# A change to a kernel

A Trainium2 kernel in Tile for eight cores. Each change is traced through the code before it is run; then its result is given, and at the end why.

## The inputs

From the reference program:

~~~python
kernel_name = 'mk_seq_preln_d1_jaxref_r8_c1e600'
_drawn_inputs = setup_float32
def setup_float32(seed: int=0):
    np.random.seed(seed)
    _w = jnp.asarray
    def _L0_attn_setup():
        import jax, jax.numpy as jnp
        import numpy as np
        import math
        N_HEADS = 16
        def _rope_tables(seq_len, head_dim):
            pos = jnp.arange(seq_len, dtype=jnp.float32)
            freqs = jnp.exp(jnp.arange(0, head_dim, 2, dtype=jnp.float32) * (-math.log(10000.0) / head_dim))
            angles = pos[:, None] * freqs[None, :]
            cos_emb = jnp.zeros((seq_len, head_dim), jnp.float32).at[:, 0::2].set(jnp.cos(angles))
            sin_emb = jnp.zeros((seq_len, head_dim), jnp.float32).at[:, 1::2].set(jnp.sin(angles))
            return (cos_emb, sin_emb)
        key = jax.random.key(0)
        ks = jax.random.split(key, 5)
        B, S, D = (2, 256, 128)
        scale = 1.0 / math.sqrt(D)
        return {'x': jax.random.normal(ks[0], (B, S, D), jnp.float32), 'Wq': jax.random.normal(ks[1], (D, D), jnp.float32) * scale, 'Wk': jax.random.normal(ks[2], (D, D), jnp.float32) * scale, 'Wv': jax.random.normal(ks[3], (D, D), jnp.float32) * scale, 'Wo': jax.random.normal(ks[4], (D, D), jnp.float32) * scale}
    _L0_attn_in = _L0_attn_setup()
    def _L0_ffn_setup():
        import jax, jax.numpy as jnp
        import numpy as np
        B, S, H, F, E = (4, 256, 128, 512, 8)
        key = jax.random.key(0)
        ks = jax.random.split(key, 8)
        s = 1.0 / np.sqrt(H)
        sf = 1.0 / np.sqrt(F)
        return {'x': jax.random.normal(ks[0], (B, S, H), jnp.float32), 'wr': jax.random.uniform(ks[1], (H, E), jnp.float32, -s, s), 'br': jax.random.uniform(ks[2], (E,), jnp.float32, -s, s), 'w1': jax.random.uniform(ks[3], (E, H, F), jnp.float32, -s, s), 'b1': jax.random.uniform(ks[4], (E, F), jnp.float32, -s, s), 'w2': jax.random.uniform(ks[5], (E, F, H), jnp.float32, -sf, sf), 'b2': jax.random.uniform(ks[6], (E, H), jnp.float32, -sf, sf)}
    _L0_ffn_in = _L0_ffn_setup()
    _d = {'L0_attn_x': _L0_attn_in['x'], 'L0_attn_Wq': _L0_attn_in['Wq'], 'L0_attn_Wk': _L0_attn_in['Wk'], 'L0_attn_Wv': _L0_attn_in['Wv'], 'L0_attn_Wo': _L0_attn_in['Wo'], 'L0_ffn_wr': _L0_ffn_in['wr'], 'L0_ffn_br': _L0_ffn_in['br'], 'L0_ffn_w1': _L0_ffn_in['w1'], 'L0_ffn_b1': _L0_ffn_in['b1'], 'L0_ffn_w2': _L0_ffn_in['w2'], 'L0_ffn_b2': _L0_ffn_in['b2']}
    _x0 = _d['L0_attn_x']
    _d['L0_attn_x'] = jax.random.normal(jax.random.fold_in(jax.random.key(0), 1), (4, 1024, 128), dtype=_x0.dtype)
    del _x0
    return _d
def setup_float32(seed=0):
    import zlib
    import numpy as np
    out = dict(_drawn_inputs(seed))
    spreads = {}
    factors = {'L0_ffn_b1': 3.119}
    for name, (base, spread) in spreads.items():
        noise = np.random.default_rng([zlib.crc32(name.encode()), seed]).standard_normal(out[name].shape)
        drawn = base * np.exp(spread * noise) if base else spread * noise
        out[name] = jnp.asarray(drawn.astype(out[name].dtype))
    for name, factor in factors.items():
        out[name] = (out[name] * factor).astype(out[name].dtype)
    return out
def setup_inputs():
    return {k: jnp.asarray(v).astype(jnp.bfloat16) for k, v in setup_float32(0).items()}
~~~

## The kernel

This version passes the check below.

~~~python
import math
import ml_dtypes
import numpy as np
import concourse.bass as bass
from concourse import mybir
DT = mybir.dt
A = mybir.AluOpType
AF = mybir.ActivationFunctionType
AX = mybir.AxisListType.X
ENG = mybir.EngineType
BF, F32, F16 = DT.bfloat16, DT.float32, DT.float16
S, D, H, HD, E, F = 1024, 128, 16, 8, 8, 512
EPS = 1e-5
NT = 4
P = "L0_attn_"
G = "L0_ffn_"
def input_shard_spec():
    return {P + "x": (("core_a", "core_b"), None, None)}
def _tables():
    pos = np.arange(S, dtype=np.float64)
    fr = np.exp(np.arange(0, HD, 2, dtype=np.float64) * (-math.log(10000.0) / HD))
    ang = pos[:, None] * fr[None, :]
    t = np.zeros((2, 128, 512), np.float64)
    for half in range(2):
        for q in range(NT):
            tok = half * 512 + np.arange(128) * NT + q
            cols = q * 128 + np.arange(128)
            for j in range(4):
                for i in range(4):
                    t[half, 32 * j + 2 * i, cols] = np.cos(ang[tok, i])
                    t[half, 32 * j + 2 * i + 1, cols] = -np.sin(ang[tok, i])
                t[half, 32 * j + 8, cols] = 1.0
    sel = np.zeros((128, 512), np.float32)
    for h in range(H):
        g, j = divmod(h, 4)
        for r in range(8):
            sel[h * 8 + 2 * (r // 2), g * 128 + 32 * j + r] = 1.0
    ident = np.eye(128, dtype=np.float32)
    cb = np.concatenate([sel, ident], 1).astype(ml_dtypes.bfloat16)
    bcol = np.zeros((128, 1), np.float32)
    for j in range(4):
        bcol[32 * j + 8] = 1.0
    iota = np.tile(np.arange(8, dtype=np.float32)[None], (128, 1))
    cf = np.concatenate([bcol, iota], 1).astype(np.float32)
    return t.astype(np.float16), cb, cf
def kernel(tc, ins, outs):
    nc = tc.nc
    tab_np, cb_np, cf_np = _tables()
    tab_d = nc.inline_tensor(tab_np, name="rope_tab")
    cb_d = nc.inline_tensor(cb_np, name="const_bf")
    cf_d = nc.inline_tensor(cf_np, name="const_f32")
    x_d = ins[P + "x"]
    out = outs[0]
    V = nc.vector
    kp = tc.sbuf_pool(name="keep", bufs=1)
    wp = tc.sbuf_pool(name="work", bufs=2)
    ep = tc.sbuf_pool(name="pexp", bufs=5)
    ppv = tc.psum_pool(name="ppv", bufs=1)
    pms = tc.psum_pool(name="pms", bufs=1)
    with kp as kp, wp as wp, ep as ep, ppv as ppv, pms as pms:
        with tc.manual_schedule(engines={ENG.PE, ENG.Activation, ENG.DVE, ENG.SP}):
            _body(tc, nc, ins, out, x_d, tab_d, cb_d, cf_d, kp, wp, ep, ppv, pms)
def _body(tc, nc, ins, out, x_d, tab_d, cb_d, cf_d, kp, wp, ep, ppv, pms):
    V, T, ACT, PL = nc.vector, nc.tensor, nc.scalar, nc.gpsimd
    psc_cm = tc.psum_pool(name="psc", bufs=2)
    psc = psc_cm.__enter__()
    def view(ap, shape, dt):
        ap = ap[: shape[0], :]
        if dt == BF:
            ap = ap.bitcast(BF)
        ap = ap[:, : int(np.prod(shape[1:]))]
        if len(shape) == 3:
            ap = ap.rearrange("p (a b) -> p a b", b=shape[2])
        return ap
    def ms(shape, dt=F32):
        return view(pms.tile([128, 512], F32, name="ms")[:], shape, dt)
    half = nc.sync.partition_id() % 2
    hs = [half, 1 - half]
    xo = [kp.tile([128, 4, 128], BF, name=f"xo{s}") for s in range(2)]
    tab = [kp.tile([128, 512], F16, name=f"tab{s}") for s in range(2)]
    cb = kp.tile([128, 640], BF, name="cb")
    cf = kp.tile([128, 9], F32, name="cf")
    wq = kp.tile([128, 128], BF, name="wq")
    wk = kp.tile([128, 128], BF, name="wk")
    wv = kp.tile([128, 128], BF, name="wv")
    wo_ = kp.tile([128, 128], BF, name="wo_")
    w1 = kp.tile([128, E, F], BF, name="w1")
    w2 = [kp.tile([128, E, 128], BF, name=f"w2_{c}") for c in range(4)]
    wr = kp.tile([128, E], BF, name="wr")
    br = kp.tile([1, E], BF, name="br")
    b1 = kp.tile([E, F], BF, name="b1")
    b2 = kp.tile([E, 128], BF, name="b2")
    xr = x_d[0].rearrange("(h p q) d -> h p q d", h=2, q=NT)
    sel, ident = cb[:, 0:512], cb[:, 512:640]
    bcol, iota8 = cf[:, 0:1], cf[:, 1:9]
    ACT.dma_start(out=wq[:], in_=ins[P + "Wq"][:, :])
    ACT.dma_start(out=cb[:], in_=cb_d[:, :])
    SP = nc.sync
    SP.dma_start(out=xo[0][:], in_=xr[bass.ds(hs[0], 1)].squeeze(0))
    SP.dma_start(out=wk[:], in_=ins[P + "Wk"][:, :])
    SP.dma_start(out=xo[1][:], in_=xr[bass.ds(hs[1], 1)].squeeze(0))
    SP.dma_start(out=tab[0][:], in_=tab_d[bass.ds(hs[0], 1)].squeeze(0))
    SP.dma_start(out=cf[:], in_=cf_d[:, :])
    SP.dma_start(out=wv[:], in_=ins[P + "Wv"][:, :])
    SP.dma_start(out=tab[1][:], in_=tab_d[bass.ds(hs[1], 1)].squeeze(0))
    SP.dma_start(out=wo_[:], in_=ins[P + "Wo"][:, :])
    SP.dma_start(out=wr[:], in_=ins[G + "wr"][:, :])
    SP.dma_start(out=br[:], in_=ins[G + "br"][:].unsqueeze(0))
    SP.dma_start(out=b1[:], in_=ins[G + "b1"][:, :])
    SP.dma_start(out=b2[:], in_=ins[G + "b2"][:, :])
    SP.dma_start(out=w1[:], in_=ins[G + "w1"][:, :, :].rearrange("e h f -> h e f"))
    w2r = ins[G + "w2"][:, :, :].rearrange("e (c f) h -> c f e h", c=4)
    for c in range(4):
        SP.dma_start(out=w2[c][:], in_=w2r[c])
    epsc = kp.tile([128, 1], F32, name="epsc")
    PL.memset(epsc[:], EPS)
    scr = kp.tile([128, 1], F32, name="scr")
    vsp = [kp.tile([128, 4, H, 9], BF, name=f"vsp{s}") for s in range(2)]
    PL.memset(vsp[0][:], 1.0)
    mhalf = kp.tile([128, 4], F32, name="mhalf")
    PL.memset(mhalf[:], -0.5)
    ones_b = kp.tile([1, 128], BF, name="ones_b")
    PL.memset(ones_b[:], 1.0)
    PL.memset(vsp[1][:], 1.0)
    xnT = [kp.tile([128, 4, 128], BF, name=f"xnT{s}") for s in range(2)]
    ksp = [[kp.tile([128, 512], BF, name=f"ksp{g}{s}") for s in range(2)] for g in range(4)]
    q0 = [kp.tile([128, 128], BF, name=f"q0{g}") for g in range(4)]
    qsp = [None] + [kp.tile([128, 4, 128], BF, name=f"qsp{b}") for b in range(1, 4)]
    wtq = kp.tile([128, 512], BF, name="wtq")
    wtk = kp.tile([128, 512], BF, name="wtk")
    wvT = kp.tile([128, 128], BF, name="wvT")
    woT = kp.tile([128, 128], BF, name="woT")
    ACT.activation(scr[:], epsc[:], AF.Sqrt)
    pw = psc.tile([128, 3, 512], F32, name="sc")
    T.matmul(pw[:, 0, :], lhsT=wq[:], rhs=sel, start=True, stop=True)
    ACT.activation(wtq[:], pw[:, 0, :], AF.Copy)
    pj = psc.tile([128, 3, 512], F32, name="sc")
    T.matmul(pj[:, 0, :], lhsT=wk[:], rhs=sel, start=True, stop=True)
    pre = ppv.tile([128, 512], F32, name="pv")
    def spin0(n, cols):
        for _ in range(n):
            T.matmul(pre[:, 0:cols], lhsT=ident, rhs=sel[:, 0:cols], start=True, stop=True)
    spin0(4, 512)
    class LN:
        pass
    ln = []
    for s in range(2):
        o = LN()
        o.st = kp.tile([128, 4, 6], F32, name=f"st{s}")
        o.m2, o.d2, o.v2, o.rs, o.ve = (kp.tile([128, 4], F32, name=f"{n}{s}") for n in ("m2", "d2", "v2", "rs", "ve"))
        o.xn = [kp.tile([128, 128], BF, name=f"xn{s}{q}") for q in range(4)]
        ln.append(o)
    def bnst(s):
        for q in range(4):
            V.bn_stats(ln[s].st[:, q, :], xo[s][:, q, :])
    def var(s):
        o = ln[s]
        V.tensor_tensor(o.d2[:], o.st[:, :, 1], o.st[:, :, 4], A.subtract)
        V.tensor_tensor(o.v2[:], o.st[:, :, 2], o.st[:, :, 5], A.add)
        V.tensor_tensor(o.d2[:], o.d2[:], o.d2[:], A.mult)
        V.scalar_tensor_tensor(o.v2[:], o.d2[:], 32.0, o.v2[:], A.mult, A.add)
    def mean(s):
        o = ln[s]
        V.tensor_tensor(o.m2[:], o.st[:, :, 1], o.st[:, :, 4], A.add)
        V.tensor_scalar(o.m2[:], o.m2[:], 0.5, None, A.mult)
    def norm(s, q):
        o = ln[s]
        V.tensor_scalar(o.xn[q][:], xo[s][:, q, :], o.m2[:, q : q + 1], o.rs[:, q : q + 1], A.subtract, A.mult)
    bnst(0)
    var(0)
    mean(0)
    ACT.activation(ln[0].ve[:], ln[0].v2[:], AF.Sqrt, scale=1.0 / 128, bias=epsc[:])
    ACT.activation(wtk[:], pj[:, 0, :], AF.Copy)
    ACT.activation(scr[:], epsc[:], AF.Exp)
    def bn1(q):
        V.bn_stats(ln[1].st[:, q, :], xo[1][:, q, :])
    bn1(0)
    V.reciprocal(ln[0].rs[:], ln[0].ve[:])
    pt = ms([128, 4, 128], BF)
    for q in range(4):
        norm(0, q)
        T.transpose(pt[:, q, :], ln[0].xn[q][:], ident)
        spin0(1 if q < 3 else 5, 128)
    bn1(1)
    bn1(2)
    bn1(3)
    V.tensor_copy(xnT[0][:], pt)
    var(1)
    V.tensor_scalar(ln[1].ve[:], ln[1].v2[:], 1.0 / 128, EPS, A.mult, A.add)
    PL.tensor_tensor(ln[1].rs[:], ln[1].ve[:], mhalf[:], A.pow)
    mean(1)
    def kproj(g, s, dst):
        T.matmul(
            dst,
            lhsT=wtk[:, g * 128 : g * 128 + 128],
            rhs=xnT[s][:].rearrange("p q t -> p (q t)"),
            start=True,
            stop=True,
        )
        V.scalar_tensor_tensor(ksp[g][s][:], dst, bcol, tab[s][:], A.add, A.mult)
    def qmm(b, g, dst):
        T.matmul(dst, lhsT=wtq[:, g * 128 : g * 128 + 128], rhs=xnT[0][:, b, :], start=True, stop=True)
    def qblock(b):
        dst = ms([128, 4, 128])
        for g in range(4):
            qmm(b, g, dst[:, g, :])
        V.tensor_tensor(
            qsp[b][:], dst, tab[0][:, b * 128 : b * 128 + 128].unsqueeze(1).to_broadcast([128, 4, 128]), A.mult
        )
    def vproj(s):
        pp = ms([128, 4, 128])
        for q in range(4):
            T.matmul(pp[:, q, :], lhsT=xnT[s][:, q, :], rhs=wvT[:], start=True, stop=True)
        V.tensor_copy(vsp[s][:, :, :, 0:8], pp.rearrange("p q (h r) -> p q h r", r=8))
    def q0rope(g):
        V.tensor_tensor(q0[g][:], pj[:, 2, g * 128 : g * 128 + 128], tab[0][:, 0:128], A.mult)
    def full_ppv():
        return ppv.tile([128, 512], F32, name="pv")
    qmm(0, 0, pj[:, 1, 0:128])
    V.tensor_tensor(q0[0][:], pj[:, 1, 0:128], tab[0][:, 0:128], A.mult)
    kproj(0, 0, pw[:, 0, :])
    for g in range(1, 4):
        qmm(0, g, pj[:, 2, g * 128 : g * 128 + 128])
    q0rope(1)
    kproj(1, 0, full_ppv()[:])
    T.matmul(pj[:, 0, 0:128], lhsT=wv[:], rhs=ident, start=True, stop=True)
    ACT.activation(wvT[:], pj[:, 0, 0:128], AF.Copy)
    for g in range(2, 4):
        q0rope(g)
    def start1():
        for q in range(4):
            norm(1, q)
        kproj(2, 0, ms([128, 512]))
    def start2():
        pt = view(full_ppv()[:], [128, 4, 128], BF)
        for q in range(4):
            T.transpose(pt[:, q, :], ln[1].xn[q][:], ident)
        vproj(0)
        V.tensor_copy(xnT[1][:], pt)
    def wo_t():
        pp = ms([128, 128])
        T.matmul(pp, lhsT=wo_[:], rhs=ident, start=True, stop=True)
        V.tensor_copy(woT[:], pp)
    def qb(b):
        return lambda: qblock(b)
    def kp_(g, s):
        return lambda: kproj(g, s, ms([128, 512]))
    chain = [
        ("M", 0, 1 if f is wo_t else 4, f)
        for f in (
            start1, start2, kp_(3, 0), kp_(0, 1), kp_(1, 1), lambda: vproj(1),
            kp_(2, 1), kp_(3, 1), qb(1), wo_t, qb(2), qb(3),
        )
    ]
    pvt = {}
    ctxq = [kp.tile([128, 128], BF, name=f"ctxq{b}") for b in range(4)]
    def qk(grp, warm=0):
        sc = psc.tile([128, 3, 512], F32, name="sc")
        for _ in range(warm):
            T.matmul(sc[:, 2, :], lhsT=ident, rhs=sel, start=True, stop=True)
        for a in range(4):
            for u, (b, g, m, j) in enumerate(grp):
                q = q0[g][32 * j : 32 * j + 32, :] if b == 0 else qsp[b][32 * j : 32 * j + 32, g, :]
                T.matmul(
                    sc[:, u, a * 128 : a * 128 + 128],
                    lhsT=ksp[g][m][32 * j : 32 * j + 32, a * 128 : a * 128 + 128],
                    rhs=q,
                    start=True,
                    stop=True,
                )
        n = len(grp)
        pe = ep.tile([128, 3, 512], BF, name="pe")
        ACT.activation(pe[:, :n, :], sc[:, :n, :], AF.Exp, scale=1.0 / math.sqrt(HD))
        return pe
    def normctx(b, h0, h1):
        n = h1 - h0
        rc = wp.tile([128, n, 1], F32, name="rc")
        V.reciprocal(rc[:], pvt[b][0][:, h0:h1, 8:9])
        V.tensor_tensor(
            ctxq[b][:, h0 * 8 : h1 * 8].rearrange("p (j r) -> p j r", r=8),
            pvt[b][0][:, h0:h1, 0:8],
            rc[:].to_broadcast([128, n, 8]),
            A.mult,
        )
    def two_runs(full, c0):
        step = 144 - c0
        return full[:, c0 : c0 + 2 * step].rearrange("p (a c) -> p a c", a=2)[:, :, 0:9]
    def pv(unit, pe, u):
        b, g, m, j = unit
        h = 4 * g + j
        first = b not in pvt
        if first:
            full = ppv.tile([128, 512], F32, name="pv")
            pvt[b] = full[:, 0:144].rearrange("p (h r) -> p h r", r=9), full
        for a in range(4):
            T.matmul(
                two_runs(pvt[b][1], 9 * h),
                lhsT=pe[:, u, a * 128 : a * 128 + 128],
                rhs=vsp[m][:, a, h, :].unsqueeze(1).to_broadcast([128, 2, 9]),
                start=first and a == 0,
                stop=m == 1 and a == 3,
                skip_group_check=True,
            )
    x1s = [kp.tile([128, 128], F32, name=f"x1_{b}") for b in range(4)]
    ohs = [kp.tile([128, E], F32, name=f"oh_{b}") for b in range(4)]
    ohTs = [kp.tile([E, 128], BF, name=f"ohT_{b}") for b in range(4)]
    hst = [kp.tile([128, 4, 128], F32, name=f"hst_{b}") for b in range(3)]
    hT = [[kp.tile([128, 2, 128], BF, name=f"hT_{b}{c}") for c in range(2)] for b in range(4)]
    ob = [kp.tile([128, n, 128], BF, name=f"ob{n}{i}") for i, n in enumerate((2, 1, 1))]
    env = {}
    def ctx_t(b, pt):
        T.matmul(pt, lhsT=ctxq[b][:], rhs=ident, start=True, stop=True)
        cT = wp.tile([128, 128], BF, name="cT")
        V.tensor_copy(cT[:], pt)
        env["cT", b] = cT
    def wo(b, py):
        T.matmul(py, lhsT=env["cT", b][:], rhs=woT[:], start=True, stop=True)
        x1 = x1s[b]
        V.tensor_tensor(x1[:], py, xo[0][:, b, :], A.add)
        st2 = wp.tile([128, 6], F32, name="st2")
        mv = wp.tile([128, 2], F32, name="mv")
        V.bn_stats(st2[:], x1[:])
        V.bn_aggr(mv[:], st2[:])
        ve = wp.tile([128, 1], F32, name="ve")
        V.tensor_scalar(ve[:], mv[:, 1:2], EPS, None, A.add)
        r2 = wp.tile([128, 1], F32, name="r2")
        PL.tensor_tensor(r2[:], ve[:], mhalf[:, 0:1], A.pow)
        env["ln", b] = mv, r2
    def ln_post(b):
        mv, r2 = env["ln", b]
        xn2 = wp.tile([128, 128], F32, name="xn2")
        V.tensor_scalar(xn2[:], x1s[b][:], mv[:, 0:1], r2[:], A.subtract, A.mult)
        hi = wp.tile([128, 128], BF, name="hi")
        V.tensor_copy(hi[:], xn2[:])
        lo = wp.tile([128, 128], BF, name="lo")
        V.tensor_tensor(lo[:], xn2[:], hi[:], A.subtract)
        env["hl", b] = hi, lo
    def x_t(b, px, st):
        for i in range(2):
            T.matmul(px[:, i, :], lhsT=env["hl", b][i][:], rhs=ident, start=st, stop=True, skip_group_check=True)
        xT = wp.tile([128, 2, 128], BF, name="xT")
        V.tensor_copy(xT[:], px)
        env["xT", b] = xT
    def router(b, pr, st):
        xT = env["xT", b]
        T.matmul(pr, lhsT=xT[:, 0, :], rhs=wr[:], start=st, stop=False, skip_group_check=True)
        T.matmul(pr, lhsT=xT[:, 1, :], rhs=wr[:], start=False, stop=False, skip_group_check=True)
        T.matmul(pr, lhsT=ones_b[:], rhs=br[:], start=False, stop=True, skip_group_check=True)
        m8 = wp.tile([128, 8], F32, name="m8")
        i8 = wp.tile([128, 8], DT.uint32, name="i8")
        lg = wp.tile([128, E], F32, name="lg")
        V.tensor_copy(lg[:], pr)
        V.max(m8[:], lg[:])
        V.max_index(i8[:], m8[:], lg[:])
        oh = wp.tile([128, E], BF, name="oh")
        V.tensor_scalar(oh[:], iota8, i8[:, 0:1], None, A.is_equal)
        PL.tensor_copy(ohs[b][:], oh[:])
        env["oh", b] = oh
    def oh_t(b, po):
        T.matmul(po, lhsT=env["oh", b][:], rhs=ident, start=True, stop=True)
        V.tensor_copy(ohTs[b][:], po)
    def xm_alloc(b):
        env["xm", b] = [wp.tile([128, 4, 128], BF, name=f"xm{i}") for i in range(2)]
        return env["xm", b]
    def xm_mul(b, i, mask):
        V.tensor_tensor(
            env["xm", b][i][:], mask, env["xT", b][:, 0, :].unsqueeze(1).to_broadcast([128, 4, 128]), A.mult
        )
    def f1mm(b, fc, e, dst):
        if e < E:
            T.matmul(
                dst,
                lhsT=w1[:, e, fc * 128 : fc * 128 + 128],
                rhs=env["xm", b][e // 4][:, e % 4, :],
                start=e == 0,
                stop=False,
            )
        else:
            T.matmul(dst, lhsT=b1[:, fc * 128 : fc * 128 + 128], rhs=ohTs[b][:], start=False, stop=True)
    def masks(b, pm):
        oh = env["oh", b]
        for e in range(E):
            T.transpose(pm[:, e, :], oh[:, e : e + 1].to_broadcast([128, 128]), ident)
        xm_alloc(b)
        for i in range(2):
            xm_mul(b, i, pm[:, 4 * i : 4 * i + 4, :])
    f1 = []
    free = [True]
    def f1_push(b):
        def part(c2, lo, hi):
            def go():
                if lo == 0:
                    env["ph"] = ms([128, 2, 128])
                for k in range(lo, hi):
                    f1mm(b, 2 * c2 + k // 9, k % 9, env["ph"][:, k // 9, :])
                if hi == 18:
                    V.tensor_copy(hst[b][:, 2 * c2 : 2 * c2 + 2, :], env["ph"])
            return go
        for c2 in range(2):
            f1.extend([(k == 2, part(c2, 6 * k, 6 * k + 6)) for k in range(3)])
    def spin(n):
        cur = pvt[max(pvt)][1] if pvt else None
        for _ in range(n):
            if cur is not None:
                T.matmul(
                    cur[:, 144:248], lhsT=ident, rhs=sel[:, 0:104], start=False, stop=False, skip_group_check=True
                )
    def masks_f1(b):
        masks(b, ms([128, 8, 128], BF))
    def oh_f1(b):
        oh_t(b, ms([E, 128]))
        f1_push(b)
    def ffn_chain(b):
        def reg(c0, c1):
            return pvt[b + 1][1][:, c0:c1]
        return [
            ("M", 1, 1, lambda: ctx_t(b, ms([128, 128]))),
            ("M", 1, 1, lambda: wo(b, ms([128, 128]))),
            ("N", 1, 0, lambda: ln_post(b)),
            ("P", 1, 2, lambda: x_t(b, reg(256, 512).rearrange("p (a t) -> p a t", a=2), False)),
            ("P", 1, 0, lambda: router(b, reg(248, 256), False)),
            ("M", 2, 8, lambda: masks_f1(b)),
            ("M", 1, 1, lambda: oh_f1(b)),
        ]
    units = []
    for b in range(4):
        if b == 0:
            order = [(g, m) for m in range(2) for g in range(4)]
        else:
            order = [(g, m) for g in range(4) for m in range(2)]
        units += [(b, g, m, j) for g, m in order for j in range(4)]
    groups = [units[i : i + 3] for i in range(0, len(units), 3)]
    tick = [0]
    def choose():
        tick[0] += 1
        did, n, fns = False, 0, []
        if chain:
            kind, delay, cost, fn = chain[0]
            if tick[0] >= env.get("last", 0) + delay and (kind != "M" or free[0]):
                chain.pop(0)
                fns.append(fn)
                env["last"] = tick[0]
                did = kind == "M"
                n = cost * 128
        if not did and f1:
            free[0], fn = f1.pop(0)
            fns.insert(0, fn)
            n += 683
        return n, fns
    def fill(want=880):
        n, fns = choose()
        spin(-(-(want - n) // 104))
        for fn in fns:
            fn()
    pes = [qk(groups[0])]
    fill()
    pes.append(qk(groups[1], 3))
    fill()
    todo = []
    for i, grp in enumerate(groups):
        if i + 2 < len(groups):
            pes.append(qk(groups[i + 2], 2 if i < 2 else 0))
        todo += [(unit, pes[i], u) for u, unit in enumerate(grp)]
        done = None
        while todo and done is None:
            unit, pe, u = todo.pop(0)
            pv(unit, pe, u)
            if unit[1:] == (3, 1, 3):
                done = unit[0]
        n, fns = choose()
        if i + 2 < len(groups):
            spin(-(-(880 - n) // 104))
        if done is not None:
            normctx(done, 0, 16)
            if done < 3:
                chain += ffn_chain(done)
                env["last"] = tick[0]
        for fn in fns:
            fn()
    print("left", len(f1), len(chain))
    while chain:
        fill(0)
    psc_cm.__exit__(None, None, None)
    with tc.psum_pool(name="pt", bufs=4) as ptl, tc.psum_pool(name="pch", bufs=2) as pch:
        _tail(locals())
def _tail(L):
    class O:
        pass
    o = O()
    o.__dict__.update(L)
    tc, nc, V, T, ACT, PL, SP = o.tc, o.nc, o.V, o.T, o.ACT, o.PL, o.SP
    env, kp, wp, ptl, hT, hst, ohTs, ohs, x1s, ob, w2, b2, ident = (
        o.env, o.kp, o.wp, o.ptl, o.hT, o.hst, o.ohTs, o.ohs, o.x1s, o.ob, o.w2, o.b2, o.ident
    )
    ms = o.ms
    def bank():
        return ptl.tile([128, 512], F32, name="t")[:]
    def cbank(shape, dt=F32):
        return o.view(o.pch.tile([128, 512], F32, name="c")[:], shape, dt)
    def gelu(b, c2, src):
        ACT.activation(hT[b][c2][:], src, AF.Gelu)
    for b in range(2):
        for c2 in range(2):
            gelu(b, c2, hst[b][:, 2 * c2 : 2 * c2 + 2, :])
    def ffn1(b):
        for c2 in range(2):
            ph = cbank([128, 2, 128])
            for c in range(2):
                for e in range(9):
                    o.f1mm(b, 2 * c2 + c, e, ph[:, c, :])
                    if e in (2, 5, 8):
                        yield
            gelu(b, c2, ph)
    pfs = {}
    def select(b, eh):
        pr = wp.tile([128, 4, 128], BF, name=f"prod{eh}")
        pfv = pfs[b][eh].rearrange("p (e h) -> p e h", e=4)
        if eh == 0:
            for e in range(4):
                ACT.activation(pr[:, e, :], pfv[:, e, :], AF.Copy, scale=ohs[b][:, e : e + 1])
        else:
            V.tensor_tensor(pr[:], pfv, ohs[b][:, 4:8].unsqueeze(2).to_broadcast([128, 4, 128]), A.mult)
        env["prod", b, eh] = pr
    def mm2(b):
        pfs[b] = [bank() for _ in range(2)]
        order = [(eh, c) for eh in range(2) for c in range(4)]
        if b == 3:
            order = [(0, 0), (0, 1), (1, 0), (1, 1), (0, 2), (0, 3), (1, 2), (1, 3)]
        for eh, c in order:
            T.matmul(
                pfs[b][eh],
                lhsT=hT[b][c // 2][:, c % 2, :],
                rhs=w2[c][:, 4 * eh : 4 * eh + 4, :].rearrange("p e h -> p (e h)"),
                start=c == 0,
                stop=c == 3,
            )
            if c == 3:
                select(b, eh)
            yield
    def acc2(b):
        po = o.ppv.tile([128, 512], F32, name="pv")[:, 0:128]
        prod = [env["prod", b, eh] for eh in range(2)]
        T.matmul(po, lhsT=ohTs[b][:], rhs=b2[:], start=True, stop=False)
        if b < 3:
            V.tensor_tensor(prod[0][:], prod[0][:], prod[1][:], A.add)
            prod = prod[:1]
        n = 4 * len(prod)
        for e in range(n):
            T.matmul(po, lhsT=ident, rhs=prod[e // 4][:, e % 4, :], start=False, stop=e == n - 1)
        V.tensor_tensor(ob[max(b - 1, 0)][:, b if b < 2 else 0, :], po, x1s[b][:], A.add)
        yield
    def bg():
        while o.f1:
            o.f1.pop(0)[1]()
            yield
        for c2 in range(2):
            gelu(2, c2, hst[2][:, 2 * c2 : 2 * c2 + 2, :])
        yield from mm2(0)
        yield from mm2(1)
        yield from acc2(0)
        yield from mm2(2)
        yield from acc2(1)
    w = bg()
    def more(n):
        for _ in range(n):
            next(w, None)
    more(2)
    o.ctx_t(3, cbank([128, 128]))
    more(2)
    o.wo(3, cbank([128, 128]))
    more(9)
    o.ln_post(3)
    more(1)
    o.x_t(3, cbank([128, 2, 128]), True)
    more(2)
    o.router(3, cbank([128, 8]), True)
    more(4)
    o.masks(3, ms([128, 8, 128], BF))
    more(3)
    o.oh_t(3, cbank([E, 128]))
    for _ in ffn1(3):
        pass
    more(100)
    dst = o.out[:, :, :].flatten().rearrange("(r p q) -> p r q", r=8, p=128)
    ev = [kp.tile([128, 8, n * 128], BF, name=f"ev{i}") for i, n in enumerate((2, 1, 1))]
    def exchange(i):
        n = (2, 1, 1)[i] * 128
        c0 = (0, 256, 384)[i]
        src = ob[i][:].rearrange("p t d -> p (t d)")
        with tc.collective(replica_groups=[list(range(8))], shared_outs=[ev[i][:]], sems=1) as cc:
            (recv,) = cc.sems
            inc = cc.remote_dma_broadcast_einops(ev[i][:], src, remote_sem=recv, repeat="R p f -> S p R f")
            cc.wait_inc(recv, inc if isinstance(inc, int) else 16, acquire=[ev[i][:]])
        SP.dma_start(out=dst[:, :, c0 : c0 + n], in_=ev[i][:])
    exchange(0)
    m3 = mm2(3)
    for _ in range(4):
        next(m3)
    for _ in acc2(2):
        pass
    exchange(1)
    for _ in m3:
        pass
    for _ in acc2(3):
        pass
    exchange(2)
~~~

## The check

Each version is built for the chip and then run in the instruction-level simulator with its race detector on. The run must end, and the outputs must be finite and agree with the reference within bounds. A version can fail by a data race, a semaphore race, a deadlock, NaN or inf, wrong values, a read of memory that it has not written, or a refusal by the build. The simulator fills memory that was never written with NaN and refuses most reads of bytes that still belong to an earlier tile. Tile gives a tile its slot at its first write; tiles of one tag take their slots in the order in which the code first writes them, while other ready work may be reordered; a deadlock over slots is found when the kernel is built.

## Change 1, to the kernel above

~~~diff
--- before.py
+++ after.py
@@ -9,6 +9,7 @@
 AX = mybir.AxisListType.X
 ENG = mybir.EngineType
 BF, F32, F16 = DT.bfloat16, DT.float32, DT.float16
+LIMIT = 0.0
 S, D, H, HD, E, F = 1024, 128, 16, 8, 8, 512
 EPS = 1e-5
 NT = 4
@@ -245,16 +246,96 @@
         return lambda: qblock(b)
     def kp_(g, s):
         return lambda: kproj(g, s, ms([128, 512]))
+    wtg = kp.tile([128, 2, 64], BF, name="wtg")
+    def guard(s):
+        if s == 0:
+            for i, w in enumerate((wtq, wtk)):
+                PL.tensor_copy(
+                    wtg[:, i, :].rearrange("p (h r) -> p h r", r=4),
+                    w[:].rearrange("p (h r) -> p h r", r=32)[:, :, 0:8:2],
+                )
+        dst = ms([128, 512])
+        T.matmul(
+            dst,
+            lhsT=wtg[:].rearrange("p a b -> p (a b)"),
+            rhs=xnT[s][:].rearrange("p q t -> p (q t)"),
+            start=True,
+            stop=True,
+        )
+        V.tensor_reduce(gmax[:, s : s + 1], dst, axis=AX, op=A.max, apply_absolute_value=True)
+    def flag():
+        gm = kp.tile([128, 1], BF, name="gm")
+        gr = kp.tile([1, 128], F32, name="gr")
+        gp = kp.tile([1, 64], F32, name="gp")
+        gb = kp.tile([1, 16], F32, name="gb")
+        g1 = kp.tile([1, 1], F32, name="g1")
+        V.tensor_tensor(gm[:], gmax[:, 0:1], gmax[:, 1:2], A.max)
+        row = ms([1, 128])
+        T.matmul(row, lhsT=gm[:], rhs=ident, start=True, stop=True)
+        V.tensor_copy(gr[:], row)
+        V.tensor_tensor(gp[:], gr[:, 0:64], gr[:, 64:128], A.mult)
+        V.reduce_sum(gb[:], gp[:].rearrange("p (h r) -> p h r", r=4), axis=AX)
+        V.reduce_max(g1[:], gb[:], axis=AX)
+        V.tensor_scalar(unsafe[:], g1[:], LIMIT * math.sqrt(HD), None, A.is_gt)
+    def slow(nlast):
+        nm = len(groups) - nlast
+        V.memset(spread[:], 0.0)
+        for b in range(4):
+            for g in range(4):
+                qa = q0[g][:] if b == 0 else qsp[b][:, g, :]
+                for j in range(4):
+                    r = slice(32 * j, 32 * j + 32)
+                    sc = psc.tile([128, 3, 512], F32, name="sc")
+                    for m in range(2):
+                        T.matmul(sc[:, m, :], lhsT=qa[r, :], rhs=ksp[g][m][r, :], start=True, stop=True)
+                    mx = wp.tile([128, 1], F32, name="mx")
+                    V.reduce_max(mx[:], sc[:, 0:2, :].rearrange("p a b -> p (a b)"), axis=AX)
+                    c = g * 128 + 32 * j + 8
+                    V.tensor_scalar(spread[:, c : c + 1], mx[:], -1.0, None, A.mult)
+                pm = ms([128, 128])
+                T.matmul(pm, lhsT=spread[:, g * 128 : g * 128 + 128], rhs=ident, start=True, stop=True)
+                V.tensor_tensor(qa, qa, pm, A.add)
+        bank = pvt[3]
+        for b in range(4):
+            pvt[b] = bank
+        seen = set()
+        redo = [list(l) for l in f1_done]
+        for i in range(nm):
+            pe = qk(groups[i], pe=pslow[i % 2])
+            for u, unit in enumerate(groups[i]):
+                b = unit[0]
+                pv(unit, pe, u, first=b not in seen)
+                seen.add(b)
+                if unit[1:] == (3, 1, 3):
+                    normctx(b, 0, 16)
+                    steps = [
+                        lambda: ctx_t(b, ms([128, 128])),
+                        lambda: wo(b, ms([128, 128])),
+                        lambda: ln_post(b),
+                        lambda: x_t(b, ms([128, 2, 128]), True),
+                        lambda: router(b, ms([128, E]), True),
+                        lambda: masks(b, ms([128, 8, 128], BF)),
+                        lambda: oh_t(b, ms([E, 128])),
+                    ]
+                    for fn in steps[: len(steps) - (len(chain) if b == 2 else 0)] + redo[b]:
+                        fn()
+        for i in range(nm, len(groups)):
+            qk(groups[i], pe=pes[i])
     chain = [
         ("M", 0, 1 if f is wo_t else 4, f)
         for f in (
             start1, start2, kp_(3, 0), kp_(0, 1), kp_(1, 1), lambda: vproj(1),
             kp_(2, 1), kp_(3, 1), qb(1), wo_t, qb(2), qb(3),
+            lambda: guard(0), lambda: guard(1), flag,
         )
     ]
+    gmax = kp.tile([128, 2], F32, name="gmax")
+    unsafe = kp.tile([1, 1], DT.int32, name="unsafe")
+    spread = kp.tile([128, 512], BF, name="spread")
+    pslow = [kp.tile([128, 3, 512], BF, name=f"pslow{i}") for i in range(2)]
     pvt = {}
     ctxq = [kp.tile([128, 128], BF, name=f"ctxq{b}") for b in range(4)]
-    def qk(grp, warm=0):
+    def qk(grp, warm=0, pe=None):
         sc = psc.tile([128, 3, 512], F32, name="sc")
         for _ in range(warm):
             T.matmul(sc[:, 2, :], lhsT=ident, rhs=sel, start=True, stop=True)
@@ -269,7 +350,8 @@
                     stop=True,
                 )
         n = len(grp)
-        pe = ep.tile([128, 3, 512], BF, name="pe")
+        if pe is None:
+            pe = ep.tile([128, 3, 512], BF, name="pe")
         ACT.activation(pe[:, :n, :], sc[:, :n, :], AF.Exp, scale=1.0 / math.sqrt(HD))
         return pe
     def normctx(b, h0, h1):
@@ -285,11 +367,11 @@
     def two_runs(full, c0):
         step = 144 - c0
         return full[:, c0 : c0 + 2 * step].rearrange("p (a c) -> p a c", a=2)[:, :, 0:9]
-    def pv(unit, pe, u):
+    def pv(unit, pe, u, first=None):
         b, g, m, j = unit
         h = 4 * g + j
-        first = b not in pvt
-        if first:
+        if first is None and b not in pvt:
+            first = True
             full = ppv.tile([128, 512], F32, name="pv")
             pvt[b] = full[:, 0:144].rearrange("p (h r) -> p h r", r=9), full
         for a in range(4):
@@ -297,7 +379,7 @@
                 two_runs(pvt[b][1], 9 * h),
                 lhsT=pe[:, u, a * 128 : a * 128 + 128],
                 rhs=vsp[m][:, a, h, :].unsqueeze(1).to_broadcast([128, 2, 9]),
-                start=first and a == 0,
+                start=bool(first) and a == 0,
                 stop=m == 1 and a == 3,
                 skip_group_check=True,
             )
@@ -308,37 +390,41 @@
     hT = [[kp.tile([128, 2, 128], BF, name=f"hT_{b}{c}") for c in range(2)] for b in range(4)]
     ob = [kp.tile([128, n, 128], BF, name=f"ob{n}{i}") for i, n in enumerate((2, 1, 1))]
     env = {}
+    def held(name, b, shape, dt):
+        if (name, b) not in env:
+            env[name, b] = kp.tile(shape, dt, name=f"{name}_{b}")
+        return env[name, b]
     def ctx_t(b, pt):
         T.matmul(pt, lhsT=ctxq[b][:], rhs=ident, start=True, stop=True)
-        cT = wp.tile([128, 128], BF, name="cT")
+        cT = held("cT", b, [128, 128], BF)
         V.tensor_copy(cT[:], pt)
         env["cT", b] = cT
     def wo(b, py):
         T.matmul(py, lhsT=env["cT", b][:], rhs=woT[:], start=True, stop=True)
         x1 = x1s[b]
         V.tensor_tensor(x1[:], py, xo[0][:, b, :], A.add)
-        st2 = wp.tile([128, 6], F32, name="st2")
-        mv = wp.tile([128, 2], F32, name="mv")
+        st2 = held("st2", b, [128, 6], F32)
+        mv = held("mv", b, [128, 2], F32)
         V.bn_stats(st2[:], x1[:])
         V.bn_aggr(mv[:], st2[:])
-        ve = wp.tile([128, 1], F32, name="ve")
+        ve = held("ve", b, [128, 1], F32)
         V.tensor_scalar(ve[:], mv[:, 1:2], EPS, None, A.add)
-        r2 = wp.tile([128, 1], F32, name="r2")
+        r2 = held("r2", b, [128, 1], F32)
         PL.tensor_tensor(r2[:], ve[:], mhalf[:, 0:1], A.pow)
         env["ln", b] = mv, r2
     def ln_post(b):
         mv, r2 = env["ln", b]
-        xn2 = wp.tile([128, 128], F32, name="xn2")
+        xn2 = held("xn2", b, [128, 128], F32)
         V.tensor_scalar(xn2[:], x1s[b][:], mv[:, 0:1], r2[:], A.subtract, A.mult)
-        hi = wp.tile([128, 128], BF, name="hi")
+        hi = held("hi", b, [128, 128], BF)
         V.tensor_copy(hi[:], xn2[:])
-        lo = wp.tile([128, 128], BF, name="lo")
+        lo = held("lo", b, [128, 128], BF)
         V.tensor_tensor(lo[:], xn2[:], hi[:], A.subtract)
         env["hl", b] = hi, lo
     def x_t(b, px, st):
         for i in range(2):
             T.matmul(px[:, i, :], lhsT=env["hl", b][i][:], rhs=ident, start=st, stop=True, skip_group_check=True)
-        xT = wp.tile([128, 2, 128], BF, name="xT")
+        xT = held("xT", b, [128, 2, 128], BF)
         V.tensor_copy(xT[:], px)
         env["xT", b] = xT
     def router(b, pr, st):
@@ -346,22 +432,21 @@
         T.matmul(pr, lhsT=xT[:, 0, :], rhs=wr[:], start=st, stop=False, skip_group_check=True)
         T.matmul(pr, lhsT=xT[:, 1, :], rhs=wr[:], start=False, stop=False, skip_group_check=True)
         T.matmul(pr, lhsT=ones_b[:], rhs=br[:], start=False, stop=True, skip_group_check=True)
-        m8 = wp.tile([128, 8], F32, name="m8")
-        i8 = wp.tile([128, 8], DT.uint32, name="i8")
-        lg = wp.tile([128, E], F32, name="lg")
+        m8 = held("m8", b, [128, 8], F32)
+        i8 = held("i8", b, [128, 8], DT.uint32)
+        lg = held("lg", b, [128, E], F32)
         V.tensor_copy(lg[:], pr)
         V.max(m8[:], lg[:])
         V.max_index(i8[:], m8[:], lg[:])
-        oh = wp.tile([128, E], BF, name="oh")
+        oh = held("oh", b, [128, E], BF)
         V.tensor_scalar(oh[:], iota8, i8[:, 0:1], None, A.is_equal)
         PL.tensor_copy(ohs[b][:], oh[:])
         env["oh", b] = oh
     def oh_t(b, po):
         T.matmul(po, lhsT=env["oh", b][:], rhs=ident, start=True, stop=True)
         V.tensor_copy(ohTs[b][:], po)
-    def xm_alloc(b):
-        env["xm", b] = [wp.tile([128, 4, 128], BF, name=f"xm{i}") for i in range(2)]
-        return env["xm", b]
+    for b in range(4):
+        env["xm", b] = [kp.tile([128, 4, 128], BF, name=f"xm{b}{i}") for i in range(2)]
     def xm_mul(b, i, mask):
         V.tensor_tensor(
             env["xm", b][i][:], mask, env["xT", b][:, 0, :].unsqueeze(1).to_broadcast([128, 4, 128]), A.mult
@@ -381,14 +466,15 @@
         oh = env["oh", b]
         for e in range(E):
             T.transpose(pm[:, e, :], oh[:, e : e + 1].to_broadcast([128, 128]), ident)
-        xm_alloc(b)
         for i in range(2):
             xm_mul(b, i, pm[:, 4 * i : 4 * i + 4, :])
     f1 = []
+    f1_done = [[], [], []]
     free = [True]
     def f1_push(b):
         def part(c2, lo, hi):
             def go():
+                f1_done[b].append(go)
                 if lo == 0:
                     env["ph"] = ms([128, 2, 128])
                 for k in range(lo, hi):
@@ -458,6 +544,13 @@
     fill()
     todo = []
     for i, grp in enumerate(groups):
+        if i == len(groups) - 2:
+            while not free[0]:
+                fill(0)
+            assert not todo
+            reg = nc.values_load(unsafe[0:1, 0:1], engines=[ENG.PE, ENG.Activation, ENG.DVE, ENG.Pool], min_val=0, max_val=1)
+            with tc.If(reg != 0):
+                slow(2)
         if i + 2 < len(groups):
             pes.append(qk(groups[i + 2], 2 if i < 2 else 0))
         todo += [(unit, pes[i], u) for u, unit in enumerate(grp)]
@@ -477,7 +570,6 @@
                 env["last"] = tick[0]
         for fn in fns:
             fn()
-    print("left", len(f1), len(chain))
     while chain:
         fill(0)
     psc_cm.__exit__(None, None, None)
~~~

### Trace

1. Hunks in diff order.
 - `LIMIT = 0.0` is added.
 - `guard` and `flag` add keep tiles `wtg`, `gm`, `gr`, `gp`, `gb`, `g1`. They use the one-slot tag `ms` and write `gmax` and `unsafe`.
 - `slow` uses tags `sc`, `ms`, `mx`, `rc`, the bank of `pvt[3]`, and `spread`, `pslow`, `q0`, `qsp`, `pes`.
 - Three chain entries are appended, and `gmax`, `unsafe`, `spread`, `pslow` are declared.
 - `qk` gains `pe`, and `pv` gains `first`.
 - `held` moves the per-block FFN tiles from `wp` to `kp`. `xm` becomes eight keep tiles and `xm_alloc` goes.
 - `f1_done` records parts.
 - At `i == len(groups) - 2` come a drain, an assert, `values_load` and `tc.If`. A print goes.

2. Which branch runs? `g1` is a maximum of products of absolute maxima, and the test is `LIMIT * math.sqrt(HD)` = 0, so `is_gt` gives 1 for random data. `slow(2)` therefore runs in the check and must be right. This forces the safe path; it still computes the full result.

3. Are the guard operands legal? `wtq` column `32*h + r` holds head h, and `[:, :, 0:8:2]` picks r = 0, 2, 4, 6, giving [128,16,4] on both sides of the Pool copy, in SBUF only. `wtg` flattens to 128 stationary columns and `xnT[s]` to 512 moving ones, so `dst` is one full bank. The reduction writes [128,1] in F32. In `flag`, `gm` as `lhsT` gives a [1,128] row, and `gp` multiplies columns 0–63 (q) by 64–127 (k), both on partition 0. The sums stay F32. `unsafe` is written in full as int32 before the load. `gmax` columns 0 and 1 are both written first. The tile names are bound before the closures run.

4. Do three more chain entries push an operation past the life of its bank? Twelve setup entries take ticks 1–12. `guard(0)` is tick 13 (i=10), where unit 31 also ends block 0. `guard(1)` and `flag` are ticks 14 and 15. Block 0 then runs `ctx_t` 16, `wo` 17, `ln_post` 18, `x_t` 19, `router` 20, `masks` 22, `oh_f1` 23. Its `x_t` writes `pvt[1]`, which lives until block 1 ends at i=21, tick 24. That fits.
 Block 1: f1 parts at 24–26 hold `free` False, so `ctx_t` is 27, `wo` 28, `ln_post` 29, `x_t` 30, `router` 31, `masks` 33, `oh_f1` 34. `pvt[2]` ends at i=31, tick 34. That fits too.
 Block 2: `ctx_t` 35, `wo` 36, `ln_post` 37, `x_t` 38, `router` 39. F1 parts at 40–42 block `masks` until 43 (i=40). `pvt[3]` exists from group 32, before tick 38.

5. What is the state at i=41? There are 128 units, so 43 groups, the last of two. `free[0]` is True, so the drain loop does nothing. Block ends fall at units 31, 63, 95. Unit 95 closes group 31, so `todo` is empty by i=41 and the assert holds. `chain` is `[oh_f1(2)]`. `f1_done` holds 6, 6, 0 parts. `steps[: 7 - 1]` for block 2 stops after `masks`, exactly what was done. `oh_f1(2)` runs after the If.

6. Is the shift in `slow` mathematically right? `ksp` row 32j+8 is (0 + 1)·1 = 1, because the selection columns there are zero and `bcol` and the table are 1. The `q` row there is 0·1 = 0. The score matmul gives [128 queries, 512 keys] for each m. The maximum goes over both. `spread[:, c]` gets the negated maximum, and the product with `ident` puts it on row 32j+8. `V.tensor_tensor(qa, qa, pm, A.add)` has one PSUM input. The bf16 rounding of the maximum is the same for all keys of a query, so it cancels in the softmax. `spread` is zeroed first and its four columns per g are rewritten for each b. Every exponent is near or below 0, so no overflow arises, and each denominator is near 1 or more.

7. Can different row tiles collide in a PSUM bank? The PSUM page of the Trainium skill warns that two row tiles may not write one bank together. In the maximum loop each j takes a new `sc` tile, and m = 0, 1 use separate banks. The third j reuses a slot only after `reduce_max` released it. In `qk` the units of a group go to different `u` banks. Units of different groups can share a j without harm. Within one `qk` tile in `slow`, same-bank repeats come only from one unit's own row tile. No collision follows.

8. Does sharing `pvt[3]`'s bank break accumulation? `seen` gives `first=True` only for a block's first unit, and `a == 0` sets `start`. By the Trainium skill's PSUM page that clears written bits across the whole bank and the next matmuls overwrite clear columns. So heads 1–15 overwrite first, then add. The scratch run at 144–152 is never read as a result. `normctx(b)` reads all 16 heads before the next block's start, and Tile orders that pair of accesses.
 Block 3 in `slow` does units 96–122. Units 123–127 come from groups 41 and 42 after the If, with `first=None` and 3 in `pvt`, hence `start=False`. They belong to heads not yet complete in the bank, so they add to or overwrite correctly. `pes[41]` and `pes[42]` are rewritten with the shifted q before those reads, so all parts of block 3 share one shift.
 Later writes to 248–511 of that bank? `x_t(2)` and `router(2)` already ran, and the redo uses `ms`.

9. Does the redo overwrite live data? Ordinary passes leave `x1s`, `hst`, `ohs`, `ohTs` per block, each in its own keep tile. `held` returns the same tile for a key. `held("xT", b)` and `env["xT", b] = xT` share a key but hold the same object, as do `cT` and `oh`. `xm` is preset for b = 0..3, which also serves `o.masks(3, ...)` in `_tail`. Nothing printed calls `xm_alloc` any more. `redo` is copied before the parts append again, so the loop is finite. The lambdas capturing b run at once. `hst[0]` and `hst[1]` are read by Gelu only in `_tail`.

10. Can slots deadlock? `ms` has one slot. Every step's tile is read by DVE before the next one's first write. `env["ph"]` is held only across contiguous parts of one c2, with no other `ms` between, because the redo parts run back to back. `sc` has two slots, and each tile is read by ACT or DVE soon after. `pslow[i % 2]` waits for `pv` reads issued earlier on PE. `ep` gets no new tile inside the If. No cycle appears.

11. Is there space? Growth per partition is about 8 KiB for `xm`, 6 for `pslow`, 1 for `spread`, and some 7 for `held` tiles, while `wp` shrinks. The whole stays near 110–120 KiB against about 208 KiB. PSUM pools are unchanged at 6 + 1 + 1 banks.

12. Is the control flow covered? The body uses PE, ACT, DVE and Pool (`PL.tensor_tensor` in `wo`, the copy in `router`), and `engines=` lists exactly those four. No DMA is issued inside. The value 1 lies within `min_val`/`max_val`. How `tc.If` behaves inside `manual_schedule` and whether SP must join is not in the printed lines. No fault can rest on it.

13. Weighing: no certain fault was found. The riskiest new access is the reuse of `pvt[3]`'s bank for all blocks, split across the If. It closes by `first=b not in seen` with `start=bool(first) and a == 0`, and by `qk(groups[i], pe=pes[i])`. The remaining risk is the builder's handling of the conditional. The forecast is a pass.

Verdict before the run: it passes the check (chance of passing: 73 in 100).

### Result

The version deadlocked.

~~~text
concourse.bass_interp.DeadlockException: Deadlock detected!
Tile oh_0_290 (needed by I-1062, InstTensorCopy from kernel.py::443) is waiting for a slot of tag 'oh_0' (without tag= or offset=, a tile's tag is its name) of pool 'keep' (bufs=1); all of that tag's slots are held by oh_0_1060.
Tile oh_1_291 (needed by I-1497, InstTensorCopy from kernel.py::443) is waiting for a slot of tag 'oh_1' (without tag= or offset=, a tile's tag is its name) of pool 'keep' (bufs=1); all of that tag's slots are held by oh_1_1495.
Tile oh_2_292 (needed by I-1825, InstTensorCopy from kernel.py::443) is waiting for a slot of tag 'oh_2' (without tag= or offset=, a tile's tag is its name) of pool 'keep' (bufs=1); all of that tag's slots are held by oh_2_1823.
If the tiles on a line above must be live at the same time, raise bufs= for their tag or give some of them another tag.
Core 0, ins I-1980, BassTileConditionalBlock from kernel.py::552 deadlocked waiting for instruction I-1062, InstTensorCopy from kernel.py::443 to complete in instruction I-1980
Core 0, ins I-1980, BassTileConditionalBlock from kernel.py::552 deadlocked waiting for instruction I-1497, InstTensorCopy from kernel.py::443 to complete in instruction I-1980
Core 0, ins I-3710, InstMatmult from kernel.py::378 deadlocked waiting for instruction I-3699, InstActivation from kernel.py::355 to complete in instruction I-3710
Core 0, ins I-3710, InstMatmult from kernel.py::378 deadlocked waiting for instruction I-3413, InstReciprocal from kernel.py::360 to complete in instruction I-3710
Core 0, ins I-3710, InstMatmult from kernel.py::378 deadlocked waiting for instruction I-3414, InstTensorTensor from kernel.py::361 to complete in instruction I-3710
Core 0, ins I-3710, InstMatmult from kernel.py::378 deadlocked waiting for instruction I-3499, InstMatmult from kernel.py::378 to start in instruction I-3710
[cut]
~~~

## Trying a fix

The message names two tiles of one tag in pool 'keep'. `ohs` declares F32 tiles with `name=f"oh_{b}"`, bufs=1. The changed line `oh = held("oh", b, [128, E], BF)` builds a keep tile whose name is `f"{name}_{b}"`, again `oh_0`, `oh_1`, `oh_2`. In `router` the `is_equal` writes the BF tile first (`oh_0_1060`) and takes the only slot. `PL.tensor_copy(ohs[b][:], oh[:])`, I-1062, then needs a slot for `oh_0_290` while reading the holder, and later `masks` and `oh_t` read the holder as well. The conditional block I-1980 waits for that copy; the matmul waits on I-3710 are likely downstream. Block 3 would meet the same clash in `_tail`. A repair can give the two live tiles distinct tags. Renaming only the new one suffices; no other `held` name matches a keep tile.

~~~diff
--- before.py
+++ after.py
@@ -439,5 +439,5 @@
         V.max(m8[:], lg[:])
         V.max_index(i8[:], m8[:], lg[:])
-        oh = held("oh", b, [128, E], BF)
+        oh = held("ohb", b, [128, E], BF)
         V.tensor_scalar(oh[:], iota8, i8[:, 0:1], None, A.is_equal)
         PL.tensor_copy(ohs[b][:], oh[:])
~~~

The BF one-hot now has tags `ohb_0` to `ohb_3`, apart from the F32 `oh_0` to `oh_3`, so the Pool copy gets its own slot in all four blocks. `held` finds its tile again under ("ohb", b), while `env["oh", b]` still serves `masks` and `oh_t`. Four extra small tiles cost at most a few hundred bytes per partition. The deadlock could have hidden a fault in the conditional or in the shared bank of `pvt[3]`, but recounting those found none. Chance of passing: 83 in 100.

The patched version passed the check.

The run confirms that a tag of its own for the BF one-hot removes the deadlock, and that no second fault fails the check, in the conditional or in the shared bank of `pvt[3]`; it was not run on a chip. The patch cures the fault and gives up no part of the change. `held` still builds its other names in the style of the `keep` tiles; none of them matches one now, so no other place needs mending.

## Why change 1 failed

Without `tag=` or `offset=`, a tile's tag is its name, and a tag in `keep` has one slot, taken at the first write and freed only after every accessor of its holder. A copy whose output needs the slot that its own source holds is one of those accessors, so it waits for itself. Before the change `oh` was a `wp` tile under tag `oh`, in another pool than the `ohs` tiles, so the two never competed for a slot.

On a chip. The build stops while the instructions are being ordered, so no program exists and nothing reaches a chip.

The trace in hindsight. Step 9 went wrong. It says that the passes leave `ohs` "each in its own keep tile", which is false for `ohs`, and that "`held` returns the same tile for a key", which is true but does not settle the slot. It checked the dictionary keys of `env` and never the string handed to `kp.tile`.

Step 10 closed with "No cycle appears" after going through `ms`, `sc`, `pslow` and `ep`, and never listed the tags that `held` adds to `keep`. Step 13's "no certain fault was found" falls with these two. The tick counts of steps 4 and 5 recount correctly. Step 2 describes `g1` loosely: `V.reduce_sum` adds four products per head before `V.reduce_max`, so it is the largest such sum; the conclusion of that step stands. The handling of the conditional, which step 13 named as the remaining risk, was not the fault, and the patched version keeps it and passes.

To carry over. When a change moves tiles into a one-slot pool under names built by a format string, write out each resulting name and compare it with every name already in that pool; two tiles with one name that must be live together, such as the source and the output of one copy, deadlock.
